# Weight staging from DRAM through the shared staging buffer into the resident weight tile, cut into smaller pieces, with shorter PE warm-up runs

A Trainium2 kernel in raw Bass, reviewed for correctness before it was run.

## The reference

~~~python
import numpy as np
import jax
import jax.numpy as jnp
def _softmax(x, axis=-1):
    return jax.nn.softmax(x, axis=axis)
def _gelu(x):
    return jax.nn.gelu(x, approximate=True)
def _silu(x):
    return jax.nn.silu(x)
def _sigmoid(x):
    return jax.nn.sigmoid(x)
def _layernorm(x, axis=-1, eps=1e-05):
    m = jnp.mean(x, axis=axis, keepdims=True)
    v = jnp.var(x, axis=axis, keepdims=True)
    return (x - m) / jnp.sqrt(v + eps)
def _scatter_add(tgt, idx, src, axis=0):
    return tgt.at[idx].add(src)
def _segment_sum(src, seg, n):
    return jax.ops.segment_sum(src, seg, n)
kernel_name = 'mk_flamingo_gated_d1_seqx_r4_c52141'
def setup_inputs(seed: int=0):
    np.random.seed(seed)
    _w = jnp.asarray
    def _rec_inputs():
        import jax
        import jax.numpy as jnp
        _rk = jax.random.key(seed)
        x = 7.22e-05 + 1 * jax.random.normal(jax.random.fold_in(_rk, 1), (8, 256, 512), jnp.float32)
        _lenS = 256 - jax.random.randint(jax.random.fold_in(_rk, 7), (8,), 0, max(1, 256 // 4) + 1, jnp.int32)
        _lenS2 = 256 - jax.random.randint(jax.random.fold_in(_rk, 8), (8,), 0, max(1, 256 // 4) + 1, jnp.int32)
        _ctx_512P = jax.random.normal(jax.random.fold_in(_rk, 11), (8, 16, 128), jnp.float32)
        _ctx_512c = jax.random.dirichlet(jax.random.fold_in(_rk, 511), 0.3 * jnp.ones((16,), jnp.float32), (8, 256))
        _ctx_512t = jnp.einsum('bsk,bkd->bsd', _ctx_512c, _ctx_512P)
        _ctx_512t = _ctx_512t * jax.lax.rsqrt(jnp.mean(jnp.square(_ctx_512t)) + 1e-12) * 0.953939
        ctx_512 = -0.000514642 + 1.00011 * (_ctx_512t + 0.3 * jax.random.normal(jax.random.fold_in(_rk, 611), (8, 256, 128), jnp.float32))
        _g = jax.random.normal(jax.random.fold_in(_rk, 9001), (2, 1), jnp.float32)
        _g = jnp.sign(_g) * jnp.maximum(jnp.abs(_g), 1.0) + (_g == 0) * 1.0
        g_xattn = _g[0]
        g_ffn = _g[1]
        return (x, ctx_512, g_xattn, g_ffn)
    x, ctx_512, g_xattn, g_ffn = _rec_inputs()
    def _L0_xattn_setup():
        import jax, jax.numpy as jnp
        import numpy as np
        import math
        NUM_Q_HEADS = 32
        NUM_KV_HEADS = 8
        key = jax.random.key(seed)
        k1, k2, k3 = jax.random.split(key, 3)
        B, S, E = (2, 512, 512)
        kv_E = NUM_KV_HEADS * (E // NUM_Q_HEADS)
        q = jax.random.normal(k1, (B, S, E), dtype=jnp.float32)
        k = jax.random.normal(k2, (B, S, kv_E), dtype=jnp.float32)
        v = jax.random.normal(k3, (B, S, kv_E), dtype=jnp.float32)
        return {'q': q, 'k': k, 'v': v}
    _L0_xattn_all = _L0_xattn_setup()
    _L0_xattn_in = {k: v for k, v in _L0_xattn_all.items() if k in ()}
    del _L0_xattn_all
    def _L0_ffn_setup():
        import jax, jax.numpy as jnp
        import numpy as np
        HIDDEN = 512
        INTER = 1408
        B, S = (2, 512)
        def _ternary(key, shape):
            return jax.random.randint(key, shape, -1, 2).astype(jnp.float32)
        key = jax.random.key(seed)
        ks = jax.random.split(key, 7)
        x = jax.random.normal(ks[0], (B, S, HIDDEN), dtype=jnp.float32)
        gate_w = _ternary(ks[1], (INTER, HIDDEN))
        up_w = _ternary(ks[2], (INTER, HIDDEN))
        down_w = _ternary(ks[3], (HIDDEN, INTER))
        gate_s = jax.random.uniform(ks[4], (INTER,), minval=0.01, maxval=0.1, dtype=jnp.float32)
        up_s = jax.random.uniform(ks[5], (INTER,), minval=0.01, maxval=0.1, dtype=jnp.float32)
        down_s = jax.random.uniform(ks[6], (HIDDEN,), minval=0.01, maxval=0.1, dtype=jnp.float32)
        return {'x': x, 'gate_w': gate_w, 'up_w': up_w, 'down_w': down_w, 'gate_s': gate_s, 'up_s': up_s, 'down_s': down_s}
    _L0_ffn_all = _L0_ffn_setup()
    _L0_ffn_in = {k: v for k, v in _L0_ffn_all.items() if k in ('gate_w', 'up_w', 'down_w', 'gate_s', 'up_s', 'down_s')}
    del _L0_ffn_all
    return {'x': x, 'ctx_512': ctx_512, 'g_xattn': g_xattn, 'g_ffn': g_ffn, 'L0_ffn_gate_w': _L0_ffn_in['gate_w'], 'L0_ffn_up_w': _L0_ffn_in['up_w'], 'L0_ffn_down_w': _L0_ffn_in['down_w'], 'L0_ffn_gate_s': _L0_ffn_in['gate_s'], 'L0_ffn_up_s': _L0_ffn_in['up_s'], 'L0_ffn_down_s': _L0_ffn_in['down_s']}
def reference(x, ctx_512, g_xattn, g_ffn, L0_ffn_gate_w, L0_ffn_up_w, L0_ffn_down_w, L0_ffn_gate_s, L0_ffn_up_s, L0_ffn_down_s):
    import jax
    import jax.numpy as jnp
    def _L0_xattn_ref(q, k, v):
        import jax, jax.numpy as jnp
        import numpy as np
        import math
        NUM_Q_HEADS = 32
        NUM_KV_HEADS = 8
        B, S, E = q.shape
        H, KV = (NUM_Q_HEADS, NUM_KV_HEADS)
        D = E // H
        G = H // KV
        scale = math.sqrt(D)
        qh = q.reshape(B, S, KV, G, D).transpose(0, 2, 3, 1, 4)
        kh = k.reshape(B, S, KV, D).transpose(0, 2, 1, 3)
        vh = v.reshape(B, S, KV, D).transpose(0, 2, 1, 3)
        scores = jnp.einsum('bkgsd,bktd->bkgst', qh, kh) / scale
        weights = jax.nn.softmax(scores, axis=-1)
        out = jnp.einsum('bkgst,bktd->bkgsd', weights, vh)
        return out.transpose(0, 3, 1, 2, 4).reshape(B, S, E)
    def _L0_ffn_ref(x, gate_w, up_w, down_w, gate_s, up_s, down_s):
        import jax, jax.numpy as jnp
        import numpy as np
        HIDDEN = 512
        INTER = 1408
        B, S = (2, 512)
        def _ternary(key, shape):
            return jax.random.randint(key, shape, -1, 2).astype(jnp.float32)
        b, s, h = x.shape
        xf = x.reshape(b * s, h)
        g = jnp.einsum('th,ih->ti', xf, gate_w) * gate_s
        u = jnp.einsum('th,ih->ti', xf, up_w) * up_s
        hdn = jax.nn.silu(g) * u
        out = jnp.einsum('ti,hi->th', hdn, down_w) * down_s
        return out.reshape(b, s, -1)
    x = x + jnp.tanh(g_xattn[0]) * _L0_xattn_ref(_layernorm(x, axis=-1), ctx_512, ctx_512)
    x = x + jnp.tanh(g_ffn[0]) * _L0_ffn_ref(_layernorm(x, axis=-1), L0_ffn_gate_w, L0_ffn_up_w, L0_ffn_down_w, L0_ffn_gate_s, L0_ffn_up_s, L0_ffn_down_s)
    return x
_drawn_inputs = setup_inputs
def setup_inputs(seed=0):
    import zlib
    import numpy as np
    out = dict(_drawn_inputs(seed))
    spreads = {}
    factors = {}
    for name, (base, spread) in spreads.items():
        noise = np.random.default_rng([zlib.crc32(name.encode()), seed]).standard_normal(out[name].shape)
        drawn = base * np.exp(spread * noise) if base else spread * noise
        out[name] = jnp.asarray(drawn.astype(out[name].dtype))
    for name, factor in factors.items():
        out[name] = (out[name] * factor).astype(out[name].dtype)
    return out
~~~

## The kernel before

This version passed the check below.

Parts that the change does not touch are left out, as marked.

~~~python
import numpy as np
import concourse.bass as bass
from concourse import mybir
from contextlib import ExitStack
F32 = mybir.dt.float32
F32R = mybir.dt.float32r
I32 = mybir.dt.int32
ALU = mybir.AluOpType
ACT = mybir.ActivationFunctionType
AX = mybir.AxisListType
P = 128
B, S, E = 8, 256, 512
T = 256
H, KV, D = 32, 8, 16
G = H // KV
ST = S // P
TT = T // P
UNITS = 4
PAIRS, UG = 4, 2
UH = PAIRS * UG
UKV = KV // 2
NPART = 4
ZROW = NPART * D
HIROW, LOROW = ZROW + 1, ZROW + 2
SROWS, DROWS = ZROW + 1, ZROW + 3
VW = 32
F = 1408
IT = F // P
KT = E // P
CH = 512
CT = CH // P
NCH = B * S // CH
HS = 3
LAG = 2
WCOLS = 3 * KT * F
WPIECES = 6
WP = WCOLS // WPIECES
WCUT = [0, 1024, 1920, WP]
EPS = 1e-5
LOW_BITS = 0xFFF
WARMUP, BUSY = 30, 5
RSCALE = 1.0 / float(D) ** 0.5
def kv_of(k, pair):
    return (k % 2) * 2 + pair // 2
def build(nc, x, ctx_n, ctx_t, g_xattn, g_ffn, weights, gate_s, up_s, down_s, out):
    q_parts = nc.dram_tensor("q_parts", [B, 2, UH, D, 2, 2, S], F32).ap()
    x1_dram = nc.dram_tensor("x1_scratch", [B * S, E], F32).ap()
    with ExitStack() as top:
        def sem(name):
            return top.enter_context(nc.semaphore(name))
        def sb(stack, name, shape, dt=F32):
            return stack.enter_context(nc.sbuf_tensor(name, shape, dt))
        def ps(stack, name, shape, dt=F32):
            return stack.enter_context(nc.psum_tensor(name, shape, dt))
        w_sb = sb(top, "w_sb", [P, WCOLS], F32R)
        ident = sb(top, "ident", [P, P])
        ident_zero = sb(top, "ident_zero", [P, P])
        gates = sb(top, "gates", [P, 2])
        tgates = sb(top, "tgates", [P, 2])
        gs_col = sb(top, "gs_col", [P, IT])
        us_col = sb(top, "us_col", [P, IT])
        half_gs = sb(top, "half_gs", [P, IT])
        hid_scale = sb(top, "hid_scale", [P, IT])
        down_row = sb(top, "down_row", [P, E])
        down_gate = sb(top, "down_gate", [P, E])
        bits = sb(top, "bits", [P, WCUT[1]], I32)
        low_bits = sb(top, "low_bits", [P, WCUT[1]], I32)
        low_col = sb(top, "low_col", [P, 1])
        low_flag = sb(top, "low_flag", [1, 1], I32)
        minus_half = sb(top, "minus_half", [P, CT])
        stats = sb(top, "stats", [P, CT, 6])
        moments = sb(top, "moments", [P, CT, 2])
        var_eps = sb(top, "var_eps", [P, CT])
        rstd = sb(top, "rstd", [P, CT])
        mean_rstd = sb(top, "mean_rstd", [P, CT])
        shift = sb(top, "shift", [P, CT])
        attn = sb(top, "attn", [P, ST, E])
        x_res = sb(top, "x_res", [P, ST, E])
        att = ExitStack()
        w_stage = sb(att, "w_stage", [P, WP])
        x_ln = sb(att, "x_ln", [P, ST, E])
        x_norm = sb(att, "x_norm", [P, ST, E])
        k_raw = sb(att, "k_raw", [ZROW, KV, T])
        qt = sb(att, "qt", [P, 2, S])
        qt_parts = [sb(att, f"qt_parts{h}", [P, 2, 2, S], F32R) for h in range(2)]
        q_st = [sb(att, f"q_st{k}", [DROWS, UH, S], F32R) for k in range(UNITS)]
        k_max = [sb(att, f"k_max{h}", [DROWS, UKV, T], F32R) for h in range(2)]
        k_exp = [sb(att, f"k_exp{h}", [DROWS, UKV, T], F32R) for h in range(2)]
        v_raw = sb(att, "v_raw", [P, TT, KV * D])
        v_aug = [sb(att, f"v_aug{h}", [P, TT, UKV, VW]) for h in range(2)]
        probs = sb(att, "probs", [P, TT, PAIRS, UG * S])
        o_sb = sb(att, "o_sb", [P, UG * S])
        rden = sb(att, "rden", [P, UG * ST, PAIRS])
        negmax = [sb(att, f"negmax{h}", [P, UH * ST]) for h in range(2)]
        m_parts = [sb(att, f"m_parts{h}", [P, 2, UH * ST], F32R) for h in range(2)]
        m_rows = [sb(att, f"m_rows{h}", [2 * UH * ST, P]) for h in range(2)]
        s_ps = [ps(att, f"s_ps{h}", [P, 2 * ST, T]) for h in range(2)]
        t_ps = [ps(att, f"t_ps{h}", [P, UG * S]) for h in range(2)]
        o_ps = ps(att, "o_ps", [P, UG * S])
        tr_ps = ps(att, "tr_ps", [P, 2 * S])
        att.close()
        ffn = ExitStack()
        c_ln = sb(ffn, "c_ln", [P, CT, E])
        c_norm = sb(ffn, "c_norm", [P, CT, E])
        xt_hi = sb(ffn, "xt_hi", [P, KT, CH], F32R)
        xt_lo = sb(ffn, "xt_lo", [P, KT, CH], F32R)
# ... lines 107 to 157 left out
        x1_stored = sem("x1_stored")
        w_in = sem("w_in")
        w_seen = sem("w_seen")
        w_set = sem("w_set")
        flag_step = sem("flag_step")
        flag_turned = sem("flag_turned")
# ... lines 164 to 180 left out
        out_stored = sem("out_stored")
        sp_passed, pool_passed, dve_passed = sem("sp_passed"), sem("pool_passed"), sem("dve_passed")
        block = top.enter_context(nc.Block())
        kt_view = ctx_t.rearrange("(v d) (b t) -> b d v t", d=D, b=B)
# ... lines 185 to 188 left out
        out_view = out.rearrange("b s e -> (b s) e").rearrange("(c ct p) e -> c p ct e", p=P, ct=CT)
        gate_w = w_sb[:, 0:KT * F].rearrange("p (k i) -> p k i", k=KT)
        up_w = w_sb[:, KT * F:2 * KT * F].rearrange("p (k i) -> p k i", k=KT)
        down_w = w_sb[:, 2 * KT * F:WCOLS].rearrange("p (i h) -> p i h", i=IT)
        attn_units = attn[:, :, :].rearrange("p st (k i g d) -> p k g st i d", k=UNITS, i=PAIRS, g=UG)
        def waited(engine, passed):
            engine.sem_inc(passed)
        LAST = B - 1
        NORMS = B - 2
        @block.sync
        def _(sp):
# ... lines 200 to 209 left out
                sp.wait_ge(qt_lo_done, 2 * b + c + 1)
                sp.dma_start(q_parts[b, c].rearrange("h d part j s -> (h d) part j s"),
                             qt_parts[c][:, :, :, :].bitcast(F32)).then_inc(qt_stored[c], 16)
            def load_q(b, k, reused):
                sp.wait_ge(qt_stored[k // 2], 16 * (b + 1))
                if reused:
                    waited(sp, sp_passed)
                    sp.wait_ge(t_done, 2 * PAIRS * (UNITS * (b - 1) + k + 1))
                waited(sp, sp_passed)
                src = q_parts[b, k // 2, :, :, :, k % 2, :].rearrange("h d part s -> (d part) h s")
                for r in range(2):
                    sp.dma_start(q_st[k][r * 2 * D:(r + 1) * 2 * D, :, :].bitcast(F32), src).then_inc(q_in[k], 16)
            def place_maxima(b, k):
                sp.wait_ge(m_copied, UNITS * b + k + 1)
                sp.dma_start(q_st[k][HIROW:LOROW + 1, :, :].bitcast(F32), m_rows[k % 2][:, :]).then_inc(m_in, 16)
            load_x(0)
            load_k(0)
            sp.wait_ge(x_normed, ST)
            load_x(1)
            store_q(0, 0)
            for k in range(2):
                load_q(0, k, False)
            store_q(0, 1)
            load_q(0, 2, False)
            load_v(0)
            sp.dma_start(gates[:, 0:1], g_xattn.partition_broadcast(P)).then_inc(gates_in, 16)
            sp.dma_start(gates[:, 1:2], g_ffn.partition_broadcast(P)).then_inc(gates_in, 16)
            load_q(0, 3, False)
            sp.wait_ge(x_normed, 2 * ST)
            load_x(2)
            store_q(1, 0)
            place_maxima(0, 0)
            sp.wait_ge(k_max_done, 2)
            load_k(1)
            sp.dma_start(gs_col[:, :], gate_s).then_inc(scales_in, 16)
            sp.dma_start(us_col[:, :], up_s).then_inc(scales_in, 16)
            sp.dma_start(down_row[:, :], down_s.partition_broadcast(P)).then_inc(scales_in, 16)
            def step(b, k, first, last):
                norming = not last and b is not NORMS
                if k == 0:
                    if not first:
                        load_q(b, 3, True)
                elif not last:
                    load_q(b + 1, k - 1, True)
                if k < 3:
                    place_maxima(b, k + 1)
                elif not last:
                    place_maxima(b + 1, 0)
                if k == 2 and not last:
                    sp.wait_ge(v_done, 2 * TT * (b + 1))
                    load_v(b + 1)
                if k == 2 and not first:
                    sp.wait_ge(x1_done, b)
                    sp.dma_start(x1w_view[b - 1], x_res[:, :, :]).then_inc(x1_stored, 16)
                if k == 3:
                    if not first:
                        sp.wait_ge(x1_stored, 16 * b)
                    sp.dma_start(x_res[:, :, :], x_view[b]).then_inc(r_in, 16)
                if k == 0 and first:
                    store_q(1, 1)
                if k == 3 and norming:
                    sp.wait_ge(k_max_done, 2 * (b + 2))
                    load_k(b + 2)
                if b is NORMS and k == 1:
                    sp.wait_ge(w_seen, 3 * WPIECES)
                    sp.wait_ge(w_set, 16 * WPIECES)
                    sp.wait_ge(x_normed, ST * B)
                    sp.dma_start(c_ln[:, :, :], x1c_view[0]).then_inc(c_in, 16)
                if norming:
                    if k == 0:
                        if not first:
                            sp.wait_ge(w_set, 16 * b)
                            sp.wait_ge(w_seen, 3 * b)
                        sp.dma_start(w_stage[:, :], weights[:, bass.ds(b * WP, WP)]).then_inc(w_in, 16)
                    if k == 1:
                        sp.wait_ge(w_in, 16 * (b + 1))
                        waited(sp, sp_passed)
                        sp.dma_start(w_sb[:, bass.ds(b * WP, WP)].bitcast(F32), w_stage[:, :]).then_inc(w_set, 16)
                if k == 3 and norming:
                    store_q(b + 2, 0)
                if k == 0 and not first and not last:
                    store_q(b + 1, 1)
            def next_x(b, k):
                if k == 2:
                    sp.wait_ge(x_normed, ST * (b + 3))
                    load_x(b + 3)
            for k in range(UNITS):
                step(0, k, True, False)
                next_x(0, k)
            with sp.Fori(1, NORMS - 1) as b:
                for k in range(UNITS):
                    step(b, k, False, False)
                    next_x(b, k)
            for k in range(UNITS):
                step(NORMS - 1, k, False, False)
            for b in (NORMS, LAST):
                for k in range(UNITS):
                    step(b, k, False, b == LAST)
            sp.wait_ge(x1_done, B)
            sp.dma_start(x1w_view[LAST], x_res[:, :, :]).then_inc(x1_stored, 16)
            sp.wait_ge(x1_stored, 16 * B)
            def load_chunk(c):
                sp.dma_start(c_ln[:, :, :], x1c_view[c]).then_inc(c_in, 16)
            def load_residual(c):
                sp.dma_start(c_res[:, :, :], x1c_view[c]).then_inc(cr_in, 16)
            def store_out(c):
                for t in range(CT):
                    sp.wait_ge(out_ready, CT * c + t + 1)
                    sp.dma_start(out_view[c, :, t, :], y_sb[:, t, :]).then_inc(out_stored, 16)
            load_residual(0)
            with sp.Fori(0, NCH - 1) as c:
                sp.wait_ge(c_normed, CT * (c + 1))
                load_chunk(c + 1)
                store_out(c)
                sp.wait_ge(out_stored, 16 * CT * (c + 1))
                load_residual(c + 1)
            store_out(NCH - 1)
            sp.wait_ge(out_stored, 16 * CT * NCH)
        @block.gpsimd
        def _(pool):
            pool.memset(ident_zero[:, :], 0.0).then_inc(filled, 1)
            pool.wait_ge(filled, 1)
            pool.affine_select(out=ident[:, :], in_=ident_zero[:, :], compare_op=ALU.not_equal, fill=1.0, base=0,
                               pattern=[[-1, P]], channel_multiplier=1).then_inc(ident_done, 1)
            pool.memset(minus_half[:, :], -0.5).then_inc(filled, 1)
            for n, keys in enumerate((k_max[0], k_exp[0], k_max[1], k_exp[1])):
                pool.wait_ge(filled, n + 2)
                pool.memset(keys[ZROW:DROWS, :, :].bitcast(F32), 1.0).then_inc(filled, 1)
            def norm_tiles(rows, n, src, dst, tiles, done):
                pool.wait_ge(moments_done, tiles)
                waited(pool, pool_passed)
                pool.tensor_scalar(var_eps[:, 0:n], moments[:, 0:n, 1], 1.0, EPS, ALU.mult, ALU.add).then_inc(norm_chain, 1)
                pool.wait_ge(norm_chain, 4 * rows + 1)
                pool.tensor_tensor(rstd[:, 0:n], var_eps[:, 0:n], minus_half[:, 0:n], ALU.pow).then_inc(norm_chain, 1)
                pool.wait_ge(norm_chain, 4 * rows + 2)
                pool.tensor_tensor(mean_rstd[:, 0:n], moments[:, 0:n, 0], rstd[:, 0:n], ALU.mult).then_inc(norm_chain, 1)
                pool.wait_ge(norm_chain, 4 * rows + 3)
                waited(pool, pool_passed)
                pool.tensor_scalar(shift[:, 0:n], mean_rstd[:, 0:n], -1.0, 0.0, ALU.mult, ALU.add).then_inc(norm_chain, 1)
                pool.wait_ge(norm_chain, 4 * rows + 4)
                waited(pool, pool_passed)
                for t in range(n):
                    pool.tensor_scalar(dst[:, t, :], src[:, t, :], rstd[:, t:t + 1], shift[:, t:t + 1],
# ... lines 353 to 363 left out
            def keys_high(b, h, reused):
                pool.wait_ge(k_in, 16 * NPART * (b + 1))
                if reused:
                    pool.wait_ge(s_done, PAIRS * (UNITS * (b - 1) + 2 * h + 2))
                    pool.wait_ge(k_exp_done, 2 * (b - 1) + h + 1)
                waited(pool, pool_passed)
                pool.tensor_scalar(k_max[h][0:ZROW, :, :], k_raw[:, h * UKV:(h + 1) * UKV, :], 1.0, 0.0,
                                   ALU.mult, ALU.add).then_inc(k_hi_done, 1)
# ... lines 372 to 381 left out
            def keys_for_exp(b, h, reused):
                pool.wait_ge(k_max_done, 2 * b + h + 1)
                if reused:
                    pool.wait_ge(t_done, 2 * PAIRS * (UNITS * (b - 1) + 2 * h + 2))
                waited(pool, pool_passed)
                pool.tensor_scalar(k_exp[h][0:ZROW, :, :], k_max[h][0:ZROW, :, :].bitcast(F32), 1.0, 0.0,
                                   ALU.mult, ALU.add).then_inc(k_exp_done, 1)
            def values(b, h, reused):
                pool.wait_ge(v_in, 16 * (b + 1))
                if reused:
                    pool.wait_ge(pv_done, TT * (UNITS * (b - 1) + 2 * h + 2))
                waited(pool, pool_passed)
                for tt in range(TT):
                    src = v_raw[:, tt, h * UKV * D:(h + 1) * UKV * D].rearrange("p (v d) -> p v d", d=D)
                    pool.tensor_scalar(v_aug[h][:, tt, :, 0:D], src, 1.0, 0.0, ALU.mult, ALU.add).then_inc(v_done, 1)
            def residual(b):
                pool.wait_ge(o_normed, UNITS * (b + 1))
                waited(pool, pool_passed)
                pool.tensor_scalar(attn[:, :, :], attn[:, :, :], tgates[:, 0:1], 0.0,
                                   ALU.mult, ALU.add).then_inc(gated_done, 1)
# ... lines 402 to 419 left out
            pool.wait_ge(tanh_done, 1)
            def step(b, k, first, last):
                norming = not last and b is not NORMS
                if k == 0:
                    if not first:
                        keys_for_exp(b, 1, True)
                    if not last:
                        keys_for_max(b + 1, 0, True)
                    if norming:
                        norm_batch(b + 2, True)
                if k == 1 and not first:
                    residual(b - 1)
                    values(b, 1, True)
# ... lines 433 to 435 left out
                if k == 3 and not last:
                    values(b + 1, 0, True)
                if k >= 2 and norming:
                    queries_low(b + 2, k - 2, True)
            for k in range(UNITS):
# ... lines 441 to 486 left out
        def _(dve):
            def tile_moments(src, t, n, col):
                dve.bn_stats(stats[:, t, :], src[:, t, :]).then_inc(stat_done, 1)
                dve.wait_ge(stat_done, n + 1)
                waited(dve, dve_passed)
                dve.bn_aggr(moments[:, t, :], stats[:, t, :]).then_inc(moments_done, 1)
            def batch_moments(b, t, reused):
# ... lines 494 to 504 left out
            def round_maxima(u, k, reused):
                dve.wait_ge(max_done, 4 * (u + 1))
                if reused:
                    dve.wait_ge(m_turned, u - 1)
                waited(dve, dve_passed)
                dve.tensor_copy(m_parts[k % 2][:, 0, :], negmax[k % 2][:, :]).then_inc(m_hi_done, 1)
            def maxima_low(u, k):
                dve.wait_ge(m_hi_done, u + 1)
                dve.tensor_tensor(m_parts[k % 2][:, 1, :], negmax[k % 2][:, :], m_parts[k % 2][:, 0, :].bitcast(F32),
                                  ALU.subtract).then_inc(m_lo_done, 1)
            turned = tr_ps[:, :].rearrange("p (j i w) -> p j i w", j=UG * ST, i=PAIRS)
            def invert(u):
                dve.wait_ge(o_turned, u + 1)
                dve.reciprocal(rden[:, :, :], turned[:, :, :, D]).then_inc(rden_done, 1)
            def divide(u, k, g):
                dve.wait_ge(rden_done, u + 1)
                mul = dve.tensor_tensor(attn_units[:, k, g], turned[:, ST * g:ST * g + ST, :, 0:D],
                                        rden[:, ST * g:ST * g + ST, :].unsqueeze(3).broadcast_to([P, ST, PAIRS, D]),
                                        ALU.mult)
                if g == UG - 1:
                    mul.then_inc(o_normed, 1)
            def fill_zero_row(k):
                dve.memset(q_st[k][ZROW:SROWS, :, :].bitcast(F32), 0.0).then_inc(padded, 1)
            for k in range(2):
                fill_zero_row(k)
            for t in range(ST):
                batch_moments(0, t, False)
            for h in range(2):
                dve.memset(v_aug[h][:, :, :, D + 1:VW], 0.0).then_inc(padded, 1)
                dve.memset(v_aug[h][:, :, :, D:D + 1], 1.0).then_inc(padded, 1)
            fill_zero_row(2)
            for t in range(ST):
                batch_moments(1, t, t == 0)
            fill_zero_row(3)
            dve.memset(bits[:, :], 0).then_inc(padded, 1)
            dve.wait_ge(padded, UNITS + 5)
            for k in range(2):
                for t in range(4):
                    maxima(0, k, t, False)
                round_maxima(k, k, False)
                maxima_low(k, k)
            def step(b, k, first, last):
                u = UNITS * b + k
                norming = not last and b is not NORMS
                ahead = (b, k + 2) if k < 2 else (b + 1, k - 2)
                for t in range(4):
                    if not (last and k >= 2):
                        maxima(*ahead, t, True)
                    if t == 2 and b is NORMS and k == 2:
                        dve.wait_ge(flag_turned, 1)
                        dve.tensor_reduce(low_flag[:, :], tr_ps[0:1, 0:P], AX.X, ALU.max).then_inc(flag_done, 1)
                    if t < ST and norming and k == 0:
                        batch_moments(b + 2, t, t == 0)
                before, maxed = not (first and k == 0), not (last and k >= 2)
                if before:
                    invert(u - 1)
                if maxed:
                    round_maxima(u + 2, k, True)
                if before:
                    if k == 1 and not first:
                        dve.wait_ge(x1_done, b)
                    divide(u - 1, (k - 1) % UNITS, 0)
                if maxed:
                    maxima_low(u + 2, k)
                if before:
                    divide(u - 1, (k - 1) % UNITS, 1)
                if norming and k:
                    n = WCUT[k] - WCUT[k - 1]
                    dve.wait_ge(w_in, 16 * (b + 1))
                    if not (first and k == 1):
                        dve.wait_ge(w_seen, 3 * b + k - 1)
                    dve.tensor_tensor(bits[:, 0:n], bits[:, 0:n], w_stage[:, WCUT[k - 1]:WCUT[k]].bitcast(I32),
                                      ALU.bitwise_or).then_inc(w_seen, 1)
                if b is NORMS and k == 0:
                    dve.wait_ge(w_seen, 3 * WPIECES)
                    dve.tensor_scalar(low_bits[:, :], bits[:, :], LOW_BITS, None, ALU.bitwise_and).then_inc(flag_step, 1)
                    dve.wait_ge(flag_step, 1)
                    dve.tensor_reduce(low_col[:, :], low_bits[:, :], AX.X, ALU.max).then_inc(flag_step, 1)
            for k in range(UNITS):
                step(0, k, True, False)
            dve.wait_ge(scales_in, 48)
            dve.tensor_scalar(half_gs[:, :], gs_col[:, :], 0.5, None, ALU.mult).then_inc(scales_done, 1)
            dve.wait_ge(scales_done, 1)
            dve.tensor_tensor(hid_scale[:, :], half_gs[:, :], us_col[:, :], ALU.mult).then_inc(scales_done, 1)
            dve.wait_ge(tanh_done, 1)
            dve.tensor_scalar(down_gate[:, :], down_row[:, :], tgates[:, 1:2], None, ALU.mult).then_inc(scales_done, 1)
            with dve.Fori(1, NORMS) as b:
                for k in range(UNITS):
                    step(b, k, False, False)
            def chunk_moments(c, t):
                dve.wait_ge(c_in, 16 * (c + 1))
                if t == 0:
                    dve.wait_ge(x_normed, ST * B)
                tile_moments(c_ln, t, ST * B + CT * c + t, t)
            def rows_low(c, m, slot):
                dve.wait_ge(c_hi_done, 2 * c + m + 1)
                dve.tensor_tensor(xt_lo[:, 2 * m:2 * m + 2, :], gu_ps[slot][:, :, :],
                                  xt_hi[:, 2 * m:2 * m + 2, :].bitcast(F32), ALU.subtract).then_inc(c_lo_done, 1)
            def hidden(c, i):
                n = IT * c + i
                slot = i % 2
                hs = i % HS
                dve.wait_ge(th_done, n + 1)
                dve.scalar_tensor_tensor(silu2[slot][:, :], th[slot][:, :], 1.0, gu_ps[slot][:, 0, :],
                                         ALU.add, ALU.mult).then_inc(silu_done, 1)
                dve.wait_ge(silu_done, n + 1)
                if i >= HS:
                    dve.wait_ge(hid_lo_done, n - HS + 1)
                dve.scalar_tensor_tensor(hid[hs][:, :], silu2[slot][:, :], hid_scale[:, i:i + 1], gu_ps[slot][:, 1, :],
                                         ALU.mult, ALU.mult).then_inc(hid_done, 1)
            def output(c):
                dve.wait_ge(cr_in, 16 * (c + 1))
                for t in range(CT):
                    dve.wait_ge(acc_done, CT * c + t + 1)
                    dve.tensor_tensor(y_sb[:, t, :], acc_ps[t][:, :], down_gate[:, :], ALU.mult).then_inc(y_done, 1)
            def chunk(c, last):
                for i in range(IT):
                    hidden(c, i)
                    if not last and 3 <= i < 3 + CT:
                        chunk_moments(c + 1, i - 3)
                if not last:
                    rows_low(c + 1, 0, 1)
                    rows_low(c + 1, 1, 0)
                output(c)
            for b in (NORMS, LAST):
                for k in range(UNITS):
                    step(b, k, False, b == LAST)
                    if b is NORMS and k >= 2:
                        for t in range(2 * k - 4, 2 * k - 2):
                            chunk_moments(0, t)
                    if b == LAST and k == 2:
                        rows_low(0, 0, 1)
                        rows_low(0, 1, 0)
            invert(UNITS * B - 1)
# ... lines 639 to 644 left out
        def _(act):
# ... lines 646 to 677 left out
            def rows_high(c, m, slot):
                act.wait_ge(c_turned, 2 * c + m + 1)
                act.activation(xt_hi[:, 2 * m:2 * m + 2, :], gu_ps[slot][:, :, :], ACT.Copy).then_inc(c_hi_done, 1)
            def step(b, k, first, last):
                u = UNITS * b + k
                for j in range(2 * PAIRS):
                    exponents(u, j, not (first and k == 0))
                    if j == 1 and not (first and k == 0):
                        copy_output(u - 1)
                    if j == 3 and not (last and k == 3):
                        copy_maxima(u + 1, k + 1, not (first and k == 0))
                    if j == 6 and k >= 2 and not last and b is not NORMS:
                        copy_queries(b + 2, k - 2)
# ... lines 691 to 730 left out
        def _(pe):
# ... lines 732 to 796 left out
            def keep_busy(n):
                for _ in range(n):
                    pe.matmul(t_ps[0][:, 0:P], ident[:, :], ident[:, :], start=True, stop=True)
            keep_busy(WARMUP)
            pe.wait_ge(filled, 6)
            pe.wait_ge(padded, UNITS + 5)
            for t in range(PAIRS):
                scores(0, 0, t, t >= 2)
                keep_busy(BUSY)
                if t == 0:
                    pe.wait_ge(qt_copied, 2)
                    turn_queries(1, 0)
            pe.wait_ge(qt_copied, 3)
            for t in range(PAIRS):
                scores(0, 1, t, True)
                keep_busy(BUSY)
                if t == 1:
                    turn_maxima(0, 0)
            pe.wait_ge(m_copied, 1)
            turn_queries(1, 1)
            def step(b, k, first, last):
                u = UNITS * b + k
                norming = not last and b is not NORMS
                ahead = (b, k + 2) if k < 2 else (b + 1, k - 2)
                started = not (first and k == 0)
                scored = not (last and k >= 2)
                before = (b, k - 1) if k else (b - 1, UNITS - 1)
                for t in range(PAIRS):
                    shifted(b, k, 2 * t, started or t >= 1)
                    if t == 3 and norming and k >= 2:
                        pe.wait_ge(m_copied, u + 2)
                        turn_queries(b + 2, k - 2)
# ... lines 829 to 843 left out
                    if t == 1 and not (last and k == 3):
                        if first and k == 0:
                            pe.wait_ge(qt_copied, 4)
                        elif first and k == 1:
                            pe.wait_ge(m_copied, 2)
                        else:
                            pe.wait_ge(o_normed, u - 1)
                        turn_maxima(u + 1, k + 1)
                if started:
                    if norming and k >= 2:
                        pe.wait_ge(qt_copied, 2 * (b + 2) + k - 1)
                    elif b is NORMS and k == 2:
                        pe.wait_ge(flag_done, 1)
                    elif last and k == 3:
                        pe.wait_ge(o_normed, u - 1)
                    else:
                        pe.wait_ge(m_copied, u + 2)
                    turn_output(u - 1)
            for k in range(UNITS):
                step(0, k, True, False)
            with pe.Fori(1, NORMS) as b:
                for k in range(UNITS):
                    step(b, k, False, False)
            for b in (NORMS, LAST):
                for k in range(UNITS):
                    step(b, k, False, b == LAST)
            weigh(LAST, UNITS - 1, 1, True)
            pe.wait_ge(o_normed, UNITS * B - 1)
            turn_output(UNITS * B - 1)
            TURNS = IT + 2
            def free_slots(c, used):
                if used <= 2:
                    pe.wait_ge(c_lo_done, 2 * c + used)
                else:
                    pe.wait_ge(hid_done, IT * c + used - 2)
            def feed_forward(kind):
                def as_kind(ap):
                    return ap if kind == F32R else ap.bitcast(kind)
                def gate_up(c, i):
                    slot = i % 2
                    free_slots(c, 2 if i == 0 else i + 1)
                    for half, w in ((0, gate_w), (1, up_w)):
                        for k in range(KT):
                            for part in (xt_hi, xt_lo):
                                mm = pe.matmul(gu_ps[slot][:, half, :], as_kind(w[:, k, i * P:(i + 1) * P]),
                                               as_kind(part[:, k, :]), start=(k == 0 and part is xt_hi),
                                               stop=(k == KT - 1 and part is xt_lo))
                    mm.then_inc(gu_done, 1)
                def down(c, i):
                    pe.wait_ge(hid_lo_done, IT * c + i + 1)
                    for t in range(CT):
                        for part in (hid_hi, hid_lo):
                            mm = pe.matmul(acc_ps[t][:, :], as_kind(part[i % HS][:, t * P:(t + 1) * P]),
                                           as_kind(down_w[:, i, :]), start=(i == 0 and part is hid_hi),
                                           stop=(i == IT - 1 and part is hid_lo))
                        if i == IT - 1:
                            mm.then_inc(acc_done, 1)
                    if i < IT - 1:
                        mm.then_inc(down_done, 1)
                def chunk(c, last):
                    for i in range(IT - 1):
                        gate_up(c, i)
                        if i >= LAG:
                            down(c, i - LAG)
                    gate_up(c, IT - 1)
                    down(c, IT - 3)
                    if not last:
                        free_slots(c, IT + 1)
                        turn_rows(c + 1, 0, 1)
                        free_slots(c, IT + 2)
                        turn_rows(c + 1, 1, 0)
                    down(c, IT - 2)
                    down(c, IT - 1)
                with pe.Fori(0, NCH - 1) as c:
                    chunk(c, False)
                chunk(NCH - 1, True)
            pe.wait_ge(o_normed, UNITS * B)
            pe.wait_ge(w_set, 16 * WPIECES)
            pe.wait_ge(flag_done, 1)
            inexact = pe.value_load(low_flag[0:1, 0:1])
            with pe.If(inexact == 0):
                feed_forward(F32R)
            with pe.Else():
                feed_forward(F32)
_INS = ["x", "ctx_n", "ctx_t", "g_xattn", "g_ffn", "weights", "gate_s", "up_s", "down_s"]
def kernel(x, ctx_512, g_xattn, g_ffn, L0_ffn_gate_w, L0_ffn_up_w, L0_ffn_down_w, L0_ffn_gate_s, L0_ffn_up_s,
           L0_ffn_down_s):
    import concourse.bacc as bacc
    from concourse.bass_utils import run_bass_kernel_spmd
    def rows_on_partitions(w):
        n = w.shape[0] // P
        return w.reshape(n, P, w.shape[1]).transpose(1, 0, 2).reshape(P, -1)
    ctx = np.asarray(ctx_512)
    arrays = {
        "x": np.asarray(x), "ctx_n": ctx, "ctx_t": ctx.reshape(B * T, KV * D).T,
        "g_xattn": np.asarray(g_xattn), "g_ffn": np.asarray(g_ffn),
        "weights": np.concatenate([rows_on_partitions(np.asarray(w).T)
                                   for w in (L0_ffn_gate_w, L0_ffn_up_w, L0_ffn_down_w)], axis=1),
        "gate_s": np.asarray(L0_ffn_gate_s).reshape(IT, P).T, "up_s": np.asarray(L0_ffn_up_s).reshape(IT, P).T,
        "down_s": np.asarray(L0_ffn_down_s),
    }
    nc = bacc.Bacc("TRN2", target_bir_lowering=False, num_devices=1)
    args = []
    for name in _INS:
        arrays[name] = np.ascontiguousarray(arrays[name])
        args.append(nc.dram_tensor(name, arrays[name].shape, F32, kind="ExternalInput").ap())
    out = nc.dram_tensor("out", [B, S, E], F32, kind="ExternalOutput").ap()
    build(nc, *args, out)
    r = run_bass_kernel_spmd(nc, [arrays], core_ids=[0])
    return r.results[0]["out"]
~~~

## The change

The feed-forward weights pass through `w_stage` into `w_sb` during the first six attention batches, and their low bits are collected on the way. The version cuts each batch's slab of 2816 columns at `WCUT` into three sub-pieces. Each sub-piece is loaded one step before it is stored, so loads, stores and the vector engine's bit check overlap and the transfers spread over the four steps of a batch. The filler matmuls are also reduced, from 30 and 5 to 20 and 4.

~~~diff
--- before.py
+++ after.py
@@ -37,9 +37,9 @@
 WP = WCOLS // WPIECES
 WCUT = [0, 1024, 1920, WP]
 EPS = 1e-5
 LOW_BITS = 0xFFF
-WARMUP, BUSY = 30, 5
+WARMUP, BUSY = 20, 4
 RSCALE = 1.0 / float(D) ** 0.5
 def kv_of(k, pair):
     return (k % 2) * 2 + pair // 2
 def build(nc, x, ctx_n, ctx_t, g_xattn, g_ffn, weights, gate_s, up_s, down_s, out):
@@ -271,21 +271,25 @@
                     sp.wait_ge(k_max_done, 2 * (b + 2))
                     load_k(b + 2)
                 if b is NORMS and k == 1:
                     sp.wait_ge(w_seen, 3 * WPIECES)
-                    sp.wait_ge(w_set, 16 * WPIECES)
+                    sp.wait_ge(w_set, 16 * 3 * WPIECES)
                     sp.wait_ge(x_normed, ST * B)
                     sp.dma_start(c_ln[:, :, :], x1c_view[0]).then_inc(c_in, 16)
-                if norming:
-                    if k == 0:
-                        if not first:
-                            sp.wait_ge(w_set, 16 * b)
-                            sp.wait_ge(w_seen, 3 * b)
-                        sp.dma_start(w_stage[:, :], weights[:, bass.ds(b * WP, WP)]).then_inc(w_in, 16)
-                    if k == 1:
-                        sp.wait_ge(w_in, 16 * (b + 1))
-                        waited(sp, sp_passed)
-                        sp.dma_start(w_sb[:, bass.ds(b * WP, WP)].bitcast(F32), w_stage[:, :]).then_inc(w_set, 16)
+                if norming and k < 3:
+                    if not first:
+                        sp.wait_ge(w_set, 16 * (3 * (b - 1) + k + 1))
+                        sp.wait_ge(w_seen, 3 * (b - 1) + k + 1)
+                    waited(sp, sp_passed)
+                    n = WCUT[k + 1] - WCUT[k]
+                    sp.dma_start(w_stage[:, WCUT[k]:WCUT[k + 1]],
+                                 weights[:, bass.ds(b * WP + WCUT[k], n)]).then_inc(w_in, 16)
+                if norming and k:
+                    n = WCUT[k] - WCUT[k - 1]
+                    sp.wait_ge(w_in, 16 * (3 * b + k))
+                    waited(sp, sp_passed)
+                    sp.dma_start(w_sb[:, bass.ds(b * WP + WCUT[k - 1], n)].bitcast(F32),
+                                 w_stage[:, WCUT[k - 1]:WCUT[k]]).then_inc(w_set, 16)
                 if k == 3 and norming:
                     store_q(b + 2, 0)
                 if k == 0 and not first and not last:
                     store_q(b + 1, 1)
@@ -569,9 +573,9 @@
                 if before:
                     divide(u - 1, (k - 1) % UNITS, 1)
                 if norming and k:
                     n = WCUT[k] - WCUT[k - 1]
-                    dve.wait_ge(w_in, 16 * (b + 1))
+                    dve.wait_ge(w_in, 16 * (3 * b + k))
                     if not (first and k == 1):
                         dve.wait_ge(w_seen, 3 * b + k - 1)
                     dve.tensor_tensor(bits[:, 0:n], bits[:, 0:n], w_stage[:, WCUT[k - 1]:WCUT[k]].bitcast(I32),
                                       ALU.bitwise_or).then_inc(w_seen, 1)
@@ -917,9 +921,9 @@
                 with pe.Fori(0, NCH - 1) as c:
                     chunk(c, False)
                 chunk(NCH - 1, True)
             pe.wait_ge(o_normed, UNITS * B)
-            pe.wait_ge(w_set, 16 * WPIECES)
+            pe.wait_ge(w_set, 16 * 3 * WPIECES)
             pe.wait_ge(flag_done, 1)
             inexact = pe.value_load(low_flag[0:1, 0:1])
             with pe.If(inexact == 0):
                 feed_forward(F32R)
~~~

## The check

The check is the build for the chip, then a run in the instruction-level simulator with its race detector on. The run must end, and the outputs must be finite and agree with the reference within bounds. The ways it can end:

A. it passes
B. a data race: two accesses to the same memory (SBUF, PSUM or DRAM) that nothing orders, a PSUM bank conflict among them
C. a semaphore race: a wait that different increments can meet, or an increment or clear that is not ordered with a wait and can change what the wait sees
D. deadlock or hang: instructions wait on each other for ever, whether the build finds the cycle, the simulator stops, or the run times out
E. NaN or inf turns up in an output or on the way
F. wrong values: finite, but they differ from the reference by more than the check allows
G. a read of memory that was never written or still holds another tile's data, or an access out of bounds
H. the build refuses the kernel: no space, an operand or instruction that the hardware rules do not allow, or a check of the builder such as low-precision accumulation
I. the chip stops the program with an error

## The review, before the run

**Totals and indices.** `WP` = 16896 / 6 = 2816, and `WCUT` gives pieces of 1024, 896 and 896 columns. `norming` holds for b = 0..5, so there are 18 loads, 18 stores and 18 `w_seen` increments. The final waits match: `16 * 3 * WPIECES` = 288 and `3 * WPIECES` = 18. The slices `b * WP + WCUT[k]` tile `weights` and `w_sb` without gap or overlap. `bits[:, 0:n]` keeps its size, and dtypes and bitcasts are unchanged.

**Deadlock.** The load of piece k is issued at step k, and its store and the DVE check come at step k+1. A reload waits only for the previous batch's store and check of the same piece. No cycle appears.

**`w_seen`.** DVE alone increments it, in order. The reload wait `3 * (b - 1) + k + 1` is exactly the count after that piece's check. Safe.

**Late readers.** PE waits for all 288 of `w_set`. The `c_ln` load, which may reuse the staging memory, waits for the full `w_set` and `w_seen`. Both waits cover every increment, so neither is ambiguous.

**PE fill.** Fewer `keep_busy` matmuls into `t_ps[0]` remove only work whose result is discarded. The waits around them stay.

**`w_in`, partial counts.** Before the change only one load was in flight: the next waited for `w_set` at 16·b, and that store had itself waited for the load. Now take b = 0. Step 0 issues load 0. Step 1 issues load 1, and only afterwards does SP run `sp.wait_ge(w_in, 16 * (3 * b + k))`, which asks for 16. Load 0 and load 1 can both be outstanding, and both add 16 to `w_in`. The value 16 can come from load 1, or from a mix of both loads' engine completions.

Nothing earlier on SP proves that load 0 has landed. `load_q` and `place_maxima` depend on attention work. DVE's own `w_in` wait comes at the end of its step 1. For b > 0 the added waits on `w_set` and `w_seen` concern batch b−1. At step 2, load 1 and load 2 stand in the same relation to the wait for 32. DVE uses the same thresholds before reading `w_stage`, so its read is equally unproven.

**`w_set`, partial counts.** Stores go out at steps 1, 2 and 3. At step 0 of the next batch SP waits for `16 * (3 * (b - 1) + 1)`, which is 16 at b = 1. The DMA that follows overwrites `w_stage[:, 0:1024]`, which store 0 reads.

**Does issue order save it?** All these DMAs come from SP. The Trainium skill's DMA page says completion is not FIFO per issuing engine, and that two in-flight DMAs on one semaphore let an intermediate wait pass early; it recommends one semaphore per in-flight slot. The visible parts of this kernel follow that discipline elsewhere. `q_in[k]` and `qt_stored[c]` are split per slot, and `out_stored` is waited on only at its full total per chunk. The new staging code is the visible exception.

If the simulator completes DMAs in order, the values would be right. The race detector should still object to a threshold that different increments can reach. The same place could instead be reported as a data race on `w_stage`.

**Least trusted place:** the shared `w_in`, with load k+1 issued before the wait for load k. The intermediate `w_set` waits come next. Three semaphores each for loads and stores, one per piece, would remove the ambiguity.

Chances: A 0.13, B 0.08, C 0.74, D 0.01, E 0.01, F 0.01, G 0.005, H 0.01, I 0.005.

Forecast: C.

## The result

The version failed with a semaphore race.

~~~text
SemaphoreRace: SP (I-113) waits for semaphore $146 w_in >= 16, which can be met by SP (I-101) (incremented it to 16) and also by SP (I-111) (incremented it to 32): on hardware the wait may pass after either.
~~~

## The repair

A later version passed the same check. Against the failing version:

~~~diff
--- before.py
+++ after.py
@@ -269,32 +269,35 @@
                     store_q(1, 1)
                 if k == 3 and norming:
                     sp.wait_ge(k_max_done, 2 * (b + 2))
                     load_k(b + 2)
                 if b is NORMS and k == 1:
                     sp.wait_ge(w_seen, 3 * WPIECES)
                     sp.wait_ge(w_set, 16 * 3 * WPIECES)
                     sp.wait_ge(x_normed, ST * B)
                     sp.dma_start(c_ln[:, :, :], x1c_view[0]).then_inc(c_in, 16)
+                if norming and k:
+                    n = WCUT[k] - WCUT[k - 1]
+                    sp.wait_ge(w_in, 16 * (3 * b + k))
+                    if not (first and k == 1):
+                        sp.wait_ge(w_set, 16 * (3 * b + k - 1))
+                    waited(sp, sp_passed)
+                    sp.dma_start(w_sb[:, bass.ds(b * WP + WCUT[k - 1], n)].bitcast(F32),
+                                 w_stage[:, WCUT[k - 1]:WCUT[k]]).then_inc(w_set, 16)
                 if norming and k < 3:
                     if not first:
-                        sp.wait_ge(w_set, 16 * (3 * (b - 1) + k + 1))
                         sp.wait_ge(w_seen, 3 * (b - 1) + k + 1)
+                        if k == 0:
+                            sp.wait_ge(w_set, 16 * 3 * b)
                     waited(sp, sp_passed)
                     n = WCUT[k + 1] - WCUT[k]
                     sp.dma_start(w_stage[:, WCUT[k]:WCUT[k + 1]],
                                  weights[:, bass.ds(b * WP + WCUT[k], n)]).then_inc(w_in, 16)
-                if norming and k:
-                    n = WCUT[k] - WCUT[k - 1]
-                    sp.wait_ge(w_in, 16 * (3 * b + k))
-                    waited(sp, sp_passed)
-                    sp.dma_start(w_sb[:, bass.ds(b * WP + WCUT[k - 1], n)].bitcast(F32),
-                                 w_stage[:, WCUT[k - 1]:WCUT[k]]).then_inc(w_set, 16)
                 if k == 3 and norming:
                     store_q(b + 2, 0)
                 if k == 0 and not first and not last:
                     store_q(b + 1, 1)
             def next_x(b, k):
                 if k == 2:
                     sp.wait_ge(x_normed, ST * (b + 3))
                     load_x(b + 3)
             for k in range(UNITS):
~~~

## Which parts matter

Each of these was run through the same check:

- only the part of the repair at lines 278 to 282 (from `if norming and k < 3:`) of the failing version: failed with a data race ("RaceCondition: Single-core race (core 0) / WRITE(w_sb) without proper synchronization with prior op WRITE(w_sb) that updates w_set to 16, but this WRITE only waited on w_set >= 0. Both are SDMA packets (numbered per (queue, engine) ring, over the whole run, in the order their producers registered them): prior is packets on HWDGE queue of SP (qSPDynamicHW) engines 0,1,2,3,4,5,6,7,8,9,10,11,12,13,14,15 (#35 on engine 0); current is packets on HWDGE queue of SP (qSPDynamicHW) engines 0,1,2,3,4,5,6,7,8,9,10,11,12,13,14,15 (#37 on engine 0): same ring (engine")
- only the part of the repair at lines 286 to 291 (from `if norming and k:`) of the failing version: failed with a semaphore race ("SemaphoreRace: DVE (I-1122) waits for semaphore $146 w_in >= 16, which can be met by SP (I-101) (incremented it to 16) and also by SP (I-111) (incremented it to 32): on hardware the wait may pass after either.")

## Why

**The fault.** Three sub-piece loads per batch now share one counting semaphore, and SP issues load k before it waits for load k−1. In SP's `step`, the block `if norming and k < 3:` stands above the block `if norming and k:`.

Take b = 0, the unrolled call `step(0, k, True, False)`. At k = 0 SP issues the load of `w_stage[:, WCUT[0]:WCUT[1]]` with `.then_inc(w_in, 16)`. At k = 1 `first` is true, so the guard waits are skipped and SP issues the second load, again adding 16. Only then does it reach `sp.wait_ge(w_in, 16 * (3 * b + k))`, which asks for 16·(0 + 1) = 16.

Two loads, each worth 16, are unwaited-for at that point. Either can bring the count to 16. That is the message: SP (I-113) waits for `w_in >= 16`, which I-101 or I-111 can meet. Only b = 0, k = 1 gives the threshold 16.

In the older version one full load was in flight at a time. Its successor waited for `w_set`, and that store had waited for `w_in`.

**What the repair does.** It moves the store block above the load block. SP now sees `w_in` at 16·(3b + k) before it issues load k, so only one load is ever outstanding. This also fixes DVE's wait, whose line is unchanged: load k cannot be issued until that threshold has been reached. It is a cure, because the earlier load has landed before the later one starts.

The repair does the same for `w_set`. `sp.wait_ge(w_set, 16 * (3 * b + k - 1))` leaves one store in flight, and `sp.wait_ge(w_set, 16 * 3 * b)` at k = 0 covers the whole previous batch before any piece is reloaded.

**What the partial runs show.** Removing only the old store block left the two loads in flight. The same race was then reported at DVE's wait, with the same two increments. So the fault lies in the overlapping loads on one semaphore, not in SP's wait alone.

Applying only the first part adds the early store and keeps the old one, so each piece is stored twice. The reported race is WRITE(`w_sb`) against WRITE(`w_sb`), which fits that duplicate. It does not show that the moved block fails by itself. Both parts are needed because together they make one move.

**What is not settled.** No run isolates the `w_set` lines. Whether the check would reject the failing version's `w_set` wait for 16 at b = 1, k = 0 is not shown: it had already stopped at `w_in`. Moving the store block without the new `w_set` waits: not run.

The repair does not touch the `WARMUP, BUSY` change, the piece bounds, DVE's threshold or the final waits for `16 * 3 * WPIECES`.

## On a chip

It could do harm. The Trainium skill's DMA page ("DMA: Bandwidth & Descriptors") says that up to 16 engines finish independently and that two DMAs in flight on one semaphore can let a wait pass before the first has landed, with stale words seen on trn2. Here the store into `w_sb` and DVE's check of the low bits could then read stale bytes of `w_stage`; how often is not shown, and load 0 is issued a whole step before the wait.

## The review in hindsight

The review forecast C and named the very wait that the tool reported. The deciding step was to count increments in flight at one concrete trip: "Step 1 issues load 1, and only afterwards does SP run `sp.wait_ge(w_in, 16 * (3 * b + k))`, which asks for 16." It then looked for an earlier wait on SP that would prove load 0 had landed, and found none in the visible code.

Its remark that DVE's read is "equally unproven" was confirmed by the run that only removed the old store block. The repair adds waits on intermediate `w_set` counts, but no run reported a fault there.

The cure it proposed, one semaphore per piece, differs from the repair that passed, which kept the shared semaphores and allowed one transfer in flight per semaphore (a load and a store may still overlap). The per-piece form is not run.

## What to carry to other kernels

When one DMA is cut into several on the same semaphore, list for each intermediate wait the increments that may be in flight at the same time when the wait is met and are not yet waited for by any engine; if together they add up to more than the wait still needs, the wait may not prove that a particular transfer has landed. Issue order on one queue does not help by itself. Wait for the earlier transfer before issuing the next, as the repair does, or wait only for the full total of the transfers in flight, as this kernel does on `out_stored`, or give each in-flight slot its own semaphore, as the Trainium skill's DMA page recommends. Check readers on other engines too, since they may use the same thresholds.
